# A change to a kernel

A Trainium2 kernel in Tile. Each change is traced through the code before it is run; then its result is given, and at the end why.

## The inputs

From the reference program:

~~~python
kernel_name = 'mk_decoder_postln_d2_seqx_r4_4b9cbd'
~~~

The reference program's inputs, by name, type and shape:

~~~text
x: float32 [8, 256, 256]
ctx_768: float32 [8, 77, 192]
L0_attn_Wq: float32 [256, 256]
L0_attn_Wk: float32 [256, 256]
L0_attn_Wv: float32 [256, 512]
L0_attn_Wg: float32 [256, 512]
L0_attn_gk_w1: float32 [256, 16]
L0_attn_gk_w2: float32 [16, 256]
L0_attn_gk_b2: float32 [256]
L0_attn_g_norm_w: float32 [128]
L0_attn_Wo: float32 [512, 256]
L0_xattn_Wq: float32 [256, 256]
L0_xattn_bq: float32 [256]
L0_xattn_Wkv: float32 [512, 192]
L0_xattn_bkv: float32 [512]
L0_xattn_Wo: float32 [256, 256]
L0_xattn_bo: float32 [256]
L0_ffn_Wg: float32 [256, 8]
L0_ffn_W1: float32 [8, 256, 512]
L0_ffn_W2: float32 [8, 256, 512]
L0_ffn_W3: float32 [8, 512, 256]
L1_attn_Wq: float32 [256, 256]
L1_attn_bq: float32 [256]
L1_attn_Wk: float32 [256, 256]
L1_attn_bk: float32 [256]
L1_attn_Wv: float32 [256, 256]
L1_attn_bv: float32 [256]
L1_attn_Wo: float32 [256, 256]
L1_attn_bo: float32 [256]
L1_xattn_Wq: float32 [256, 256]
L1_xattn_bq: float32 [256]
L1_xattn_Wk: float32 [192, 256]
L1_xattn_bk: float32 [256]
L1_xattn_Wv: float32 [192, 256]
L1_xattn_bv: float32 [256]
L1_xattn_Wo: float32 [256, 256]
L1_xattn_bo: float32 [256]
L1_ffn_gate_w: float32 [8, 256]
L1_ffn_w1: float32 [8, 256, 256]
L1_ffn_b1: float32 [8, 256]
L1_ffn_w2: float32 [8, 256, 256]
L1_ffn_b2: float32 [8, 256]
~~~

## The kernel

This version passes the check below. Parts that the changes do not touch are left out, as marked.

~~~python
from contextlib import ExitStack
import numpy as np
import concourse.bass as bass
import concourse.tile as tile
from concourse import mybir
from concourse._compat import with_exitstack
from concourse.masks import make_identity
F32 = mybir.dt.float32
BF16 = mybir.dt.bfloat16
I32 = mybir.dt.int32
AF = mybir.ActivationFunctionType
ALU = mybir.AluOpType
AX = mybir.AxisListType
PSUM = bass.MemoryType.PSUM
P = 128
B, S, D = 8, 256, 256
NT = B * S
# ... lines 18 to 20 left out
H, DH = 16, 16
GH, DV = 4, 128
NE = 8
FF = 512
CAP = int(1.25 * NT / NE)
NB0 = 2 * NT // P + NE - 1
NBS = 2 * NT // P + NE // 2
NS = -(-CAP // P)
NB1 = NE * NS
EPS = 1e-5
BIG = 1e30
LEAST = 1.8048514e-35
WIDTHS = (1, 2, 4, 8, 16, 32, 64, 128)
# ... lines 34 to 36 left out
def decoder_kernel(ctx: ExitStack, tc: tile.TileContext, a, out):
    nc = tc.nc
    cpool = ctx.enter_context(tc.tile_pool(name="const", bufs=1))
    small = ctx.enter_context(tc.tile_pool(name="small", bufs=4))
    ps = ctx.enter_context(tc.tile_pool(name="ps", bufs=8, space=PSUM))
    dram = ctx.enter_context(tc.tile_pool(name="dram", bufs=1, space=bass.MemoryType.DRAM))
    def mm(dst, pairs):
        n = len(pairs)
        for i, (l, r) in enumerate(pairs):
            nc.tensor.matmul(dst, l, r, start=(i == 0), stop=(i == n - 1))
    def load(pool, name, src, shape, pattern=None, eng=None, **kw):
        t = pool.tile(shape, F32, tag=name, name=name)
        (eng or nc.sync).dma_start(out=t, in_=src.rearrange(pattern, **kw) if pattern else src)
        return t
    def load_k(pool, name, src, n, eng=None):
        return load(pool, name, src, [P, src.shape[0] // P, n], "(c p) n -> p c n", p=P, eng=eng)
    def load_192(pool, name, src, n, eng=None):
        t = pool.tile([P, 2, n], F32, tag=name, name=name)
        (eng or nc.sync).dma_start(out=t[:, 0, :], in_=src[0:P, :])
        (eng or nc.sync).dma_start(out=t[0:DC - P, 1, :], in_=src[P:DC, :])
        return t
    def load_row(pool, name, src):
        n = src.shape[0]
# ... lines 60 to 62 left out
    def load_col(pool, name, src, eng=None):
        return load(pool, name, src, [P, src.shape[0] // P], "(c p) -> p c", eng, p=P)
    ident = cpool.tile([P, P], F32, tag="ident", name="ident")
    make_identity(nc, ident)
    mhalf = cpool.tile([P, GH], F32, tag="mhalf", name="mhalf")
    nc.gpsimd.memset(mhalf, -0.5)
    ones = cpool.tile([P, P], F32, tag="ones", name="ones")
    nc.gpsimd.memset(ones, 1.0)
    x = cpool.tile([P, NC, D], F32, tag="x", name="x")
    xT = cpool.tile([P, 2, NT], F32, tag="xT", name="xT")
    def load_batch(b):
        nc.sync.dma_start(
            out=x[:, 2 * b:2 * b + 2, :],
            in_=a["x"][S * b:S * (b + 1), :].rearrange("(c p) d -> p c d", p=P),
# ... lines 77 to 81 left out
    waiting = {}
    def moments(b, y):
        st = small.tile([P, 2, 6], F32, tag="st2", name="st2")
        mv = small.tile([P, 2, 2], F32, tag="mv2", name="mv2")
        rs = small.tile([P, 2], F32, tag="rs2", name="rs2")
        nm = small.tile([P, 2], F32, tag="nm2", name="nm2")
        for c in range(2):
            nc.vector.bn_stats(st[:, c, :], y[:, c, :])
        for c in range(2):
            nc.vector.bn_aggr(mv[:, c, :], st[:, c, :])
        nc.gpsimd.tensor_scalar(rs, mv[:, :, 1], EPS, None, ALU.add)
        nc.gpsimd.tensor_tensor(rs, rs, mhalf[:, 0:2], ALU.pow)
# ... lines 94 to 99 stand in the diff
            nc.scalar.activation(
                x[:, 2 * b + c, :], y[:, c, :], AF.Identity, bias=nm[:, c:c + 1], scale=rs[:, c:c + 1]
            )
    def add_residual(b, p, res, wk):
        y = wk.tile([P, 2, D], F32, tag="y2", name="y2")
        nc.vector.tensor_tensor(y, p, res, ALU.add)
        moments(b, y)
    def keep_rate(n):
        p = ps.tile([P, 512], F32, tag="ps", name="p_none")
        for i in range(n):
            nc.tensor.matmul(p[:, 0:P], ident, ident, start=True, stop=True)
    def turn_batch(b):
        pt = ps.tile([P, 2, 2, P], F32, tag="ps", name="pt_x")
# ... lines 113 to 115 left out
        nc.scalar.copy(
            xT[:, :, S * b:S * (b + 1)], pt.rearrange("p k c t -> p k (c t)")
# ... lines 118 to 127 left out
    def alternate(first, second):
        n, m = len(first), len(second)
        r = [((k + 1) / n, 0, f) for k, f in enumerate(first)] + [((k + 1) / m, 1, f) for k, f in enumerate(second)]
        return [f for _, _, f in sorted(r, key=lambda e: e[:2])]
    def gla(late_loads):
        back = ExitStack()
        bw = back.enter_context(tc.tile_pool(name="gla_bw", bufs=1, side="right", reuse_waits="tile"))
        bk = back.enter_context(tc.tile_pool(name="gla_bk", bufs=2, side="right", reuse_waits="tile"))
        front = ExitStack()
        wp = front.enter_context(tc.tile_pool(name="gla_w", bufs=1, reuse_waits="tile"))
        gp = front.enter_context(tc.tile_pool(name="gla_g", bufs=2, reuse_waits="tile"))
        wk = front.enter_context(tc.tile_pool(name="gla_wk", bufs=2, reuse_waits="tile"))
        w1 = wp.tile([P, 2, 32], F32, tag="w1", name="w1")
        w2 = wp.tile([64, 256], F32, tag="w2", name="w2")
        one = wp.tile([64, 1], F32, tag="one", name="one")
        nc.vector.memset(w1, 0.0)
        nc.vector.memset(w2, 0.0)
        nc.vector.memset(one, 0.0)
        nc.sync.dma_start(
            out=w1[:, :, 0:16], in_=a["L0_attn_gk_w1"].rearrange("(c p) n -> p c n", p=P)
# ... lines 148 to 150 left out
        for i in range(2):
            nc.gpsimd.dma_start(out=w2[32 * i:32 * i + 16, :], in_=a["L0_attn_gk_w2"])
# ... lines 153 to 164 left out
        def kept(pool, shape, tag, value, n=2):
            r = []
            for i in range(n):
                t = pool.tile(shape, F32, tag=f"{tag}{i}", name=f"{tag}{i}")
                (nc.gpsimd if len(made) % 2 else nc.vector).memset(t, value)
                made.append(t)
                r.append(t)
            return r
# ... lines 173 to 176 left out
        qT, kT, v, gate, bT, po_, on, near_ = {}, {}, {}, {}, {}, {}, {}, {}
        def turn_in(b):
            pt = ps.tile([P, 2, 2, P], F32, tag="ps", name="pt_in")
# ... lines 180 to 186 left out
                p = ps.tile([P, 2, S], F32, tag="ps", name="p_" + name)
# ... lines 188 to 196 left out
            p = ps.tile([P, 2, S], F32, tag="ps", name="p_r")
# ... lines 198 to 203 left out
            z = ps.tile([P, 2, S], F32, tag="ps", name="p_z")
# ... lines 205 to 223 left out
        def levels(b, first, end):
            for l, w in enumerate(WIDTHS[first:end], first):
# ... lines 226 to 230 left out
                for n, d, side in (("q", qls, 1), ("k", kls, 0)):
# ... lines 232 to 234 left out
                    last = w == WIDTHS[-1]
# ... lines 236 to 253 left out
            p = ps.tile([P, 512], F32, tag="ps", name="p_v")
# ... lines 255 to 266 left out
            p = ps.tile([P, 512], F32, tag="ps", name="p_g")
# ... lines 268 to 270 left out
            p = near_[b, c] = [ps.tile([P, 2, NEAR, 32], F32, tag="ps", name="p_near") for _ in range(2)]
# ... lines 272 to 302 left out
            p = [ps.tile([P, 2, 2, P], F32, tag="ps", name="p_far") for _ in range(2)]
# ... lines 304 to 327 left out
            po = ps.tile([P, GH, DV], F32, tag="ps", name="p_o")
# ... lines 329 to 343 left out
            on[b, c] = bk.tile([P, GH, DV], F32, tag="on", name="on")
# ... lines 345 to 351 left out
            pt = ps.tile([P, GH, P], F32, tag="ps", name="pt_o")
# ... lines 353 to 356 left out
        def project(b):
            py = ps.tile([P, 2, D], F32, tag="ps", name="p_y")
# ... lines 359 to 394 left out
        def first():
            p = ps.tile([P, 512], F32, tag="ps", name="p_first")
            for i in range(4):
                nc.tensor.transpose(p[:, i * P:(i + 1) * P], ident, ident)
            t = small.tile([P, 1], F32, tag="first", name="first")
# ... lines 400 to 405 left out
        last = round_of(steps, B - 1)
# ... lines 407 to 417 left out
    class Steps:
        def __init__(self, w, mxs, wk, bk, clamp=None):
# ... lines 420 to 429 left out
            p = ps.tile([P, S], F32, tag="ps", name="p_q")
# ... lines 431 to 440 left out
        def less_max(self, b):
            mx = self.mxs[b % 2]
            p = ps.tile([P, 2, P], BF16, tag="ps", name="p_mx")
# ... lines 444 to 446 left out
            nc.scalar.copy(self.mT[b], p.rearrange("p c q -> p (c q)"))
        def shift(self, b, tiles, t, n):
            for a_ in range(2):
                for j in range(4):
                    r = slice(32 * j, 32 * j + 32)
                    nc.tensor.matmul(
                        tiles[j][0:n, a_, :], chosen[r, 2 * t + a_, 0:n], self.mT[b][r, :],
                        start=False, stop=(a_ == 1), skip_group_check=True,
                    )
        def keep(self, b, h, pv):
            if h == 0:
                self.u[b] = self.bk.tile([P, 4, S], F32, tag="u", name="u")
            nc.scalar.copy(
# ... lines 460 to 462 left out
        def divide(self, b):
            u = self.u.pop(b)
            o = self.o[b] = self.bk.tile([P, 2, H, DH], F32, tag="o", name="o")
            for c in range(2):
                pt = ps.tile([P, H, 32], F32, tag="ps", name="pt_u")
# ... lines 468 to 472 left out
                rc = small.tile([P, H], F32, tag="rc", name="rc")
                nc.vector.reciprocal(rc, pt[:, :, DH])
                nc.vector.tensor_tensor(
                    o[:, c], pt[:, :, 0:DH], rc.unsqueeze(2).broadcast_to([P, H, DH]), ALU.mult
                )
        def residual(self, b):
            if self.bo is None:
                self.y[b] = x[:, 2 * b:2 * b + 2, :]
                return
            xb = self.y[b] = self.bk.tile([P, 2, D], F32, tag="xb", name="xb")
            nc.gpsimd.tensor_tensor(
                xb, x[:, 2 * b:2 * b + 2, :], self.bo.unsqueeze(1).broadcast_to([P, 2, D]), ALU.add
            )
        def turn(self, b):
            o = self.o[b]
            pt = ps.tile([P, 2, 2, P], F32, tag="ps", name="pt_o")
# ... lines 489 to 492 left out
                    )
            oT = self.o[b] = self.bk.tile([P, 2, 2, P], F32, tag="oT", name="oT")
            nc.scalar.copy(oT.rearrange("p c k t -> p (c k t)"), pt.rearrange("p c k t -> p (c k t)"))
        def project(self, b):
            oT = self.o.pop(b)
            py = self.py[b] = ps.tile([P, 2, D], F32, tag="ps", name="p_y")
            for c in range(2):
# ... lines 500 to 505 stand in the diff
        keys = kvp.tile([P, 2, B, 2, KV], F32, tag="keys", name="keys")
        vals = kvp.tile([P, B, H, 32], F32, tag="vals", name="vals")
        nc.gpsimd.memset(vals[:, :, :, DH:32], 1.0)
        def key_part(t, four):
            p = ps.tile([P, 4, KV], F32, tag="ps", name="p_k")
            s = slice(4 * four * KV, 4 * (four + 1) * KV)
            mm(p.rearrange("p b m -> p (b m)"), [
# ... lines 513 to 515 left out
            bs = slice(4 * four, 4 * four + 4)
            nc.scalar.activation(
                keys[:, t, bs, 0, :], p, AF.Identity, bias=bk[:, t:t + 1], scale=half[:, 0:1]
            )
            nc.vector.tensor_scalar(
                keys[:, t, bs, 1, :], p, half[:, 1:2], bk[:, 2 + t:3 + t], ALU.mult, ALU.add
            )
        def value_part(b):
            p = ps.tile([P, D], F32, tag="ps", name="p_v")
            s = slice(b * KV, (b + 1) * KV)
# ... lines 526 to 537 left out
    def xattn(w, given, clamp, route, es):
        context, keys, vals = given
        wk = es.enter_context(tc.tile_pool(name="x_wk", bufs=2, reuse_waits="tile"))
        st = Steps(w, max_buffers(wk), wk, wk, clamp)
        def maxima(b, c):
            tiles = [ps.tile([P, 4, KV], F32, tag="ps", name="p_s") for _ in range(4)]
            for t in range(2):
                for j in range(4):
                    r = slice(32 * j, 32 * j + 32)
# ... lines 547 to 550 left out
            for j, p in enumerate(tiles):
                nc.vector.tensor_reduce(st.less(b)[:, c, j, :], p, AX.X, ALU.max, negate=True)
        weights = {}
        def weigh(b, t):
            tiles = [ps.tile([P, 2, S], F32, tag="ps", name="p_st") for _ in range(4)]
            for i in range(2):
                for j in range(4):
                    r = slice(32 * j, 32 * j + 32)
# ... lines 559 to 572 left out
            pv = ps.tile([P, 2, S], F32, tag="ps", name="p_pv")
# ... lines 574 to 580 left out
        if clamp is None:
            return [
# ... lines 583 to 587 left out
                (st.settle, -1),
# ... lines 589 to 594 left out
                (norm, -1),
# ... lines 596 to 605 left out
            ], [
                (st.turn, -1),
                (st.project, -1),
                (st.settle, -1),
                *route(1, 1)[0:1],
                *route(2, 1)[0:1],
                (norm, -1),
# ... lines 613 to 618 left out
        plain, give = route(3, 0)
        return [
# ... lines 621 to 623 left out
            (norm, -2),
            (weigh, 0, 0),
            (st.project, -1),
            (weigh, 0, 1),
            (clip, 0, 0),
            (maxima, 1, 0),
            (average, 0, 0),
            (clip, 0, 1),
            (maxima, 1, 1),
            (average, 0, 1),
            (st.parts, 1),
# ... lines 635 to 663 stand in the diff
        wkk, bk, wv, bv = w[2:6]
        tk = es.enter_context(tc.tile_pool(name="s_tk", bufs=2, side="right", reuse_waits="tile"))
        kvp = fs.enter_context(tc.tile_pool(name="s_kv", bufs=1, side="right", reuse_waits="tile"))
        wk = fs.enter_context(tc.tile_pool(name="s_wk", bufs=2, side="right", reuse_waits="tile"))
        st = Steps(w, max_buffers(kvp), wk, tk)
        vals = []
        for i in range(2):
            v = kvp.tile([P, 2, H, 32], F32, tag=f"vals{i}", name=f"vals{i}")
            nc.gpsimd.memset(v[:, :, :, DH:32], 1.0)
            vals.append(v)
        kTs, weights = {}, {}
        def keys(b, h):
            if h == 0:
                kTs[b] = wk.tile([P, 2, 2, S], F32, tag="kT", name="kT")
            p = ps.tile([P, S], F32, tag="ps", name="p_k")
            mm(p, [(wkk[:, dc, h * P:(h + 1) * P], xT[:, dc, S * b:S * (b + 1)]) for dc in range(2)])
            for i in range(2):
                nc.scalar.activation(
                    kTs[b][:, h, i, :], p, AF.Identity,
                    bias=bk[:, 2 * i + h:2 * i + h + 1], scale=half[:, i:i + 1],
                )
        def values(b):
            p = ps.tile([P, 2, D], F32, tag="ps", name="p_v")
# ... lines 687 to 694 left out
        def masked(c, name):
            tiles = [ps.tile([P, 2, S], F32, tag="ps", name=name) for _ in range(4)]
            o = slice((1 - c) * P, (2 - c) * P)
            for j in range(4):
                nc.tensor.matmul(
                    tiles[j][:, :, o], identb, masks[:, c, :].unsqueeze(1).broadcast_to([P, 2, P]),
                    start=True, stop=False, skip_group_check=True,
                )
            return tiles
        def maxima(b, c, t):
            tiles = masked(c, "p_s")
            for j in range(4):
                r = slice(32 * j, 32 * j + 32)
                nc.tensor.matmul(
                    tiles[j].rearrange("p a m -> p (a m)"), st.qT[b][r, t, c * P:(c + 1) * P],
                    kTs[b][r, t, :, :].rearrange("p a m -> p (a m)"),
                    start=False, stop=True, skip_group_check=True,
                )
            for j, p in enumerate(tiles):
                nc.vector.tensor_reduce(
                    st.less(b)[:, c, j, 2 * t:2 * t + 2], p, AX.X, ALU.max, negate=True
                )
        def weigh(b, t, c):
            tiles = [ps.tile([P, 2, S], F32, tag="ps", name="p_st") for _ in range(4)]
# ... lines 719 to 741 left out
            pv = ps.tile([P, 2, S], F32, tag="ps", name="p_pv")
# ... lines 743 to 780 left out
    class Route:
        def __init__(self, layer, wg, pool, work):
            self.layer, self.wg, self.pool, self.work = layer, wg, pool, work
            self.rows = dram.tile([NC, 1 if layer else 2, P, D], F32, tag="rows", name="rows")
# ... lines 785 to 800 left out
        def kept(self, shape, tag, dtype=F32):
            return self.pool.tile([P, *shape], dtype, tag=tag, name=tag)
        def temp(self, shape, tag, dtype=F32, **kw):
            return self.work.tile([P, *shape], dtype, tag=tag, name=tag, **kw)
# ... lines 805 to 818 left out
            p = ps.tile([P, 512], F32, tag="ps", name="p_l")
# ... lines 820 to 830 left out
        def rank(self, b):
# ... lines 832 to 841 left out
            shape = [P, n, NE, NE]
# ... lines 843 to 862 left out
            p = self.p[b] = ps.tile([P, 512], F32, tag="ps", name="p_rank")
# ... lines 864 to 870 left out
        def place(self, b):
# ... lines 872 to 877 left out
            if self.layer:
                far = self.temp([4, NE], "far")[:, 0:n]
                last = caps[:, 1, 0:NE].unsqueeze(1).broadcast_to([P, n, NE])
                nc.vector.tensor_tensor(far, pos, last, ALU.is_ge)
                nc.vector.scalar_tensor_tensor(far, far, 8192.0, pos, ALU.mult, ALU.add)
                pos = far
            t = self.temp([2, n, NE], f"t{n}")
            q = self.temp([2, n], f"q{n}")
            for k in range(2):
                nc.vector.tensor_tensor(t[:, k], self.m[:, k, cs, :], pos, ALU.mult)
            nc.vector.tensor_reduce(q, t, AX.X, ALU.add)
            row, blk = self.row[:, :, cs], self.blk[:, :, cs]
            bi = self.temp([2, n], f"bi{n}", I32)
# ... lines 891 to 894 left out
            if self.layer:
                oh = self.oh[b] = self.temp([2, n, P], f"oh{n}", BF16, bufs=1)
                shape = [P, 2, n, NB1]
                ob = self.temp([2, n, NB1], f"ob{n}", BF16, bufs=1)
                nc.vector.tensor_tensor(
                    ob, iota[:, 0:NB1].unsqueeze(1).unsqueeze(1).broadcast_to(shape),
                    blk.unsqueeze(3).broadcast_to(shape), ALU.is_equal,
                )
                o2 = self.ob[b] = self.temp([2, n, 2, NB1], f"o2{n}", BF16, bufs=1)
                nc.vector.tensor_scalar(o2[:, :, :, 0, :], ob, tid[:, 0:1], None, ALU.mult)
                nc.vector.tensor_tensor(
                    o2[:, :, :, 1, :], ob, turns(cs).unsqueeze(3).broadcast_to(shape), ALU.mult
# ... lines 907 to 909 left out
            shape = [P, 2, n, P]
            nc.vector.tensor_tensor(
                oh, iotab.unsqueeze(1).unsqueeze(1).broadcast_to(shape), row.unsqueeze(3).broadcast_to(shape),
                ALU.is_equal,
            )
        def enter(self, b):
            cs = self.chunks(b)
            if cs is None or not self.layer:
                return
            oh, ob = self.oh.pop(b), self.ob.pop(b)
            p = ps.tile([P, 512], F32, tag="ps", name="p_tok")
# ... lines 921 to 924 left out
            nc.vector.scalar_tensor_tensor(
                self.table, p[:, NB1:2 * NB1], float(P), self.table, ALU.mult, ALU.add
            )
            nc.vector.tensor_tensor(self.table, self.table, p[:, 0:NB1], ALU.add)
        def choose(self):
            p = ps.tile([P, 512], F32, tag="ps", name="p_cnt")
            mm(p[:, 0:NE], [(onesb, self.acc[:, NC, :])])
# ... lines 932 to 946 stand in the diff
            sa = self.temp([2, NC], "sa", BF16)
            f = self.first.unsqueeze(1).broadcast_to([P, NC, NE])
            nc.vector.tensor_tensor(own[:, 0], self.sel, f, ALU.mult)
            nc.vector.tensor_tensor(own[:, 1], self.acc[:, 0:NC, :], f, ALU.mult)
            with nc.allow_low_precision("whole numbers up to 16"):
                nc.vector.tensor_reduce(sa, own, AX.X, ALU.add)
            p = ps.tile([P, 512], F32, tag="ps", name="p_rank")
            mm(p[:, 0:NC], [(upper, sa[:, 0]), (onesb, sa[:, 1])])
            q = self.temp([NC], "q")
            blk = self.temp([NC], "blk")
            bi = self.temp([NC], "bi", I32)
            row = self.temp([NC], "row", BF16)
# ... lines 959 to 964 left out
            ob = self.temp([NC, NS], "ob", BF16)
            o2 = self.temp([NC, 2, NS], "o2", BF16)
            shape = [P, NC, NS]
            nc.vector.tensor_tensor(
                ob, iota[:, 0:NS].unsqueeze(1).broadcast_to(shape), blk.unsqueeze(2).broadcast_to(shape), ALU.is_equal
            )
            nc.vector.tensor_scalar(o2[:, :, 0, :], ob, tid[:, 0:1], None, ALU.mult)
            nc.vector.tensor_tensor(
                o2[:, :, 1, :], ob, iota[:, 1:1 + NC].unsqueeze(2).broadcast_to(shape), ALU.mult
            )
            p = ps.tile([P, 512], F32, tag="ps", name="p_tok")
            for h in range(2):
                oh = self.temp([NC // 2, P], "oh", BF16)
                shape = [P, NC // 2, P]
                nc.vector.tensor_tensor(
                    oh, iotab.unsqueeze(1).broadcast_to(shape),
                    row[:, h * (NC // 2):(h + 1) * (NC // 2)].unsqueeze(2).broadcast_to(shape), ALU.is_equal,
                )
                for c in range(NC // 2):
                    nc.tensor.matmul(
# ... lines 985 to 1001 stand in the diff
            nc.vector.tensor_tensor(w, w, self.first.unsqueeze(1).broadcast_to([P, NC, NE]), ALU.mult)
            ws = self.temp([NC], "ws")
            nc.vector.tensor_reduce(ws, w, AX.X, ALU.add)
            pt = ps.tile([P, 512], F32, tag="ps", name="pt_w")
            nc.tensor.transpose(pt[0:NC, 0:P], ws, ident)
            wT = self.temp([P], "wT")
            nc.scalar.copy(wT[0:NC, :], pt[0:NC, 0:P])
            wrows = dram.tile([NT, 1], F32, tag="wrows", name="wrows")
            nc.sync.dma_start(out=wrows.rearrange("(c p) o -> c (p o)", p=P), in_=wT[0:NC, :])
            return wrows
        def plain(self, b):
            moments(b, x[:, 2 * b:2 * b + 2, :])
        def give(self, b):
            y, rs, nm = waiting.pop(b)
            o = self.temp([2, D], "plain", bufs=2)
            for c in range(2):
                nc.scalar.activation(o[:, c, :], y[:, c, :], AF.Identity, bias=nm[:, c:c + 1], scale=rs[:, c:c + 1])
            self.given.append(nc.sync.dma_start(
                out=out[S * b:S * (b + 1), :].rearrange("(c p) d -> p c d", p=P), in_=o
            ))
    def routing(route):
        def steps(i, late):
            return [
# ... lines 1025 to 1027 left out
                [lambda b: route().plain(b), lambda b: route().give(b)],
            ][i]
        return steps
    def turns(cs):
        return iota[:, 1:1 + 2 * NC].rearrange("p (c k) -> p k c", k=2)[:, :, cs]
    def gather(out, table, index):
        nc.gpsimd.indirect_dma_start(
            out=out, out_offset=None, in_=table,
            in_offset=bass.IndirectOffsetOnAxis(ap=index, axis=0),
        )
    def scatter(table, index, rows, sent):
        s = nc.gpsimd.indirect_dma_start(
            out=table, out_offset=bass.IndirectOffsetOnAxis(ap=index, axis=0), in_=rows, in_offset=None,
        )
        for other in sent:
            tc.declare_no_dep(s.ins, other.ins, reason="no two slots go to one place")
        sent.append(s)
    def load_back(z, rows, sent):
        s = nc.sync.dma_start(out=z, in_=rows)
        for other in sent:
            tc.add_manual_dep(
                s.ins, other.ins.name,
                mybir.DependencyInfo(mybir.DependencyClass.Sync, mybir.DependencyReason.DATA),
                reason="any block may have written these rows",
            )
    def returned(ys, n):
# ... lines 1054 to 1071 left out
    def ffn0(r, w1, w2, w3, ys, dump, meanwhile):
        rows = r.rows.rearrange("c k p d -> (c k p) d")
        with ExitStack() as es:
            es.enter_context(tc.manual_schedule(engines=ORDERED - {mybir.EngineType.Pool}))
            gp = es.enter_context(tc.tile_pool(name="f_g", bufs=1, reuse_waits="tile"))
            wk = es.enter_context(tc.tile_pool(name="f_wk", bufs=3, reuse_waits="tile"))
            p = ps.tile([P, 512], F32, tag="ps", name="p_cnt")
# ... lines 1079 to 1086 left out
            before = gp.tile([P, NE, NE], F32, tag="before", name="before")
# ... lines 1088 to 1098 left out
            pt = ps.tile([P, 512], F32, tag="ps", name="p_tok")
# ... lines 1100 to 1117 left out
            tok = gp.tile([P, NB0], I32, tag="tok", name="tok")
# ... lines 1119 to 1125 left out
            be = gp.tile([P, NB0], F32, tag="be", name="be")
# ... lines 1127 to 1151 left out
                pt = ps.tile([P, 512], F32, tag="ps", name="pt_g")
# ... lines 1153 to 1156 left out
            def hidden(i):
                xg = xgs.pop(i)
                e = nc.tensor.value_load(bi[0:1, i:i + 1], min_val=0, max_val=NE - 1)
                u = ps.tile([P, FF], F32, tag="ps", name="p_u")
                v = ps.tile([P, FF], F32, tag="ps", name="p_v")
                for w, p in ((w1, u), (w2, v)):
                    for dc in range(2):
                        nc.tensor.matmul(
                            p, xg[:, dc, :], w[:, bass.ds(e * (2 * FF) + dc * FF, FF)],
# ... lines 1166 to 1171 left out
            def turn_hidden(i):
                h, e = hs.pop(i)
                pt = ps.tile([P, 512], F32, tag="ps", name="pt_h")
                for f in range(4):
                    nc.tensor.transpose(pt[:, f * P:(f + 1) * P], h[:, f * P:(f + 1) * P], ident)
                hT = wk.tile([P, 512], F32, tag="hT", name="hT")
                nc.scalar.copy(hT, pt)
                hTs[i] = hT, e
            def output(i):
                hT, e = hTs.pop(i)
                y = ps.tile([P, D], F32, tag="ps", name="p_y")
                for f in range(4):
                    nc.tensor.matmul(
                        y, hT[:, f * P:(f + 1) * P], w3[:, bass.ds(e * (4 * D) + f * D, D)],
# ... lines 1186 to 1189 left out
                scatter(ys, dst[:, i:i + 1], yo, sent)
            def blocks(first, end):
                for i in range(first - 4, end + 1):
# ... lines 1193 to 1195 left out
                    if i >= 4 and meanwhile:
                        meanwhile.pop(0)()
                    for f, n in ((fetch, i + 4), (hidden, i), (output, i - 1), (turn_hidden, i), (turn_rows, i + 2)):
                        if first <= n < end:
                            f(n)
            blocks(0, NBS)
            n = nc.values_load(used[0:1, 0:1], min_val=1, max_val=NB0)
            with tc.If(n > NBS):
                blocks(NBS, NB0)
            return wgt, sent
    def ffn1(r, b1, b2, b1r, w1, w2, ys, dump):
        rows = r.rows.rearrange("c k p d -> (c k p) d")
        with ExitStack() as es:
            es.enter_context(tc.manual_schedule(engines=ORDERED - {mybir.EngineType.Pool}))
            gp = es.enter_context(tc.tile_pool(name="m_g", bufs=1, reuse_waits="tile"))
            wk = es.enter_context(tc.tile_pool(name="m_wk", bufs=3, reuse_waits="tile"))
# ... lines 1212 to 1239 stand in the diff
                        sums[i][:, k, :], lT[:, f, :], w[:, bass.ds(e * (2 * D) + f * D, D)],
                        start=False, stop=(f == 1), skip_group_check=True,
                    )
            def turned(t, name):
                pt = ps.tile([P, 512], F32, tag="ps", name="pt_" + name)
# ... lines 1245 to 1292 stand in the diff
                s.ins, other.ins.name,
                mybir.DependencyInfo(mybir.DependencyClass.Sync, mybir.DependencyReason.DATA),
                reason="it writes the same rows",
            )
    def all_experts(r, b1, b2, w1, w2, ys, dump, rows):
        with ExitStack() as es:
            gp = es.enter_context(tc.tile_pool(name="a_g", bufs=1, reuse_waits="tile"))
            wk = es.enter_context(tc.tile_pool(name="a_wk", bufs=3, reuse_waits="tile"))
# ... lines 1301 to 1306 left out
            src = gp.tile([P, NB1], I32, tag="src", name="src")
            dst = gp.tile([P, NB1], I32, tag="dst", name="dst")
            none = gp.tile([P, NB1], F32, tag="none", name="none")
            at = gp.tile([P, NB1], F32, tag="at", name="at")
            ch = gp.tile([P, NB1], F32, tag="ch", name="ch")
            nc.vector.tensor_scalar(at, r.table, -float(P), 0.0, ALU.add, ALU.max)
            nc.vector.tensor_scalar(ch, at, 1.0 / (2 * P), 1.0 / (4 * P) - 0.5, ALU.mult, ALU.add)
            nc.vector.tensor_copy(src, ch)
            nc.vector.tensor_copy(ch, src)
            nc.vector.scalar_tensor_tensor(at, ch, -2.0 * P, at, ALU.mult, ALU.add)
            nc.vector.tensor_scalar(none, at, float(P), -float(P), ALU.is_ge, ALU.mult)
            nc.vector.tensor_tensor(at, at, none, ALU.add)
            nc.vector.scalar_tensor_tensor(src, ch, float(P), at, ALU.mult, ALU.add)
            nc.vector.scalar_tensor_tensor(none, r.table, 0.0, dump[:, 0:NB1], ALU.is_equal, ALU.mult)
            nc.vector.scalar_tensor_tensor(dst, r.table, -float(P), none, ALU.add, ALU.add)
            wgt = gp.tile([P, 2, NC], F32, tag="wgt", name="wgt")
            nc.vector.tensor_tensor(r.lg, r.lg, r.keep.unsqueeze(1).broadcast_to([P, NC, NE]), ALU.mult)
# ... lines 1324 to 1326 left out
            nc.vector.tensor_reduce(wgt, t, AX.X, ALU.add)
            sent = []
            for e in range(NE):
                xg = wk.tile([P, 2, NS * P], F32, tag="xgT", name="xgT")
                for i in range(NS):
                    g = wk.tile([P, D], F32, tag="xg", name="xg", bufs=6)
                    gather(g, rows, src[:, NS * e + i:NS * e + i + 1])
                    pt = ps.tile([P, 512], F32, tag="ps", name="pt_g")
                    for dc in range(2):
                        nc.tensor.transpose(pt[:, dc * P:(dc + 1) * P], g[:, dc * P:(dc + 1) * P], ident)
# ... lines 1337 to 1343 stand in the diff
                    nc.scalar.activation(hT[:, f, :], u, AF.Silu, bias=b1[:, e, f:f + 1])
                for i in range(NS):
                    y = ps.tile([P, D], F32, tag="ps", name="p_y")
                    yo = wk.tile([P, D], F32, tag="yo", name="yo", bufs=6)
                    mm(y, [(hT[:, f, i * P:(i + 1) * P], w2[:, e, f, :]) for f in range(2)])
# ... lines 1349 to 1355 stand in the diff
                    m = 2 * b + c
                    for k in range(2):
                        nc.vector.scalar_tensor_tensor(
                            y[:, c, :], z[:, 2 * c + k, :], wgt[:, k, m:m + 1], y[:, c, :] if k else x[:, m, :],
# ... lines 1360 to 1367 stand in the diff
                after(r.given[-1], earlier)
    def attn_weights(pool, n, wide, eng=None):
        lk = load_192 if wide else load_k
        bq = load_col(pool, n + "bq", a[n + "_bq"], eng)
        return (
            load_k(pool, n + "wq", a[n + "_Wq"], D, eng), bq,
            lk(pool, n + "wk", a[n + "_Wk"], D, eng), load_col(pool, n + "bk", a[n + "_bk"], eng),
            lk(pool, n + "wv", a[n + "_Wv"], D, eng), load_row(pool, n + "bv", a[n + "_bv"]),
            load_k(pool, n + "wo", a[n + "_Wo"], D, eng), load_row(pool, n + "bo", a[n + "_bo"]),
# ... lines 1377 to 1385 left out
    ys = dram.tile([2 * NT + P * NB0, D], F32, tag="ys", name="ys")
    right, early = ExitStack(), ExitStack()
    with tc.tile_pool(name="x0_w", bufs=1) as xw:
        lent = {}
        def late_loads():
# ... lines 1391 to 1395 left out
            lent["b1"] = load(aw, "b1", a["L1_ffn_b1"], [P, NE, 2], "e (f p) -> p e f", p=P)
            for n, shape in (("upper", [P, P]), ("iota", [P, P]), ("tid", [P, NC]), ("dump", [P, NB0]),
                             ("half", [P, 2]), ("chosen", [P, 4])):
                lent[n] = load(aw, n, a["c_" + n], shape)
# ... lines 1400 to 1402 left out
        ctxT, tri, wg0, wg1, b1, iota, tid, dump, caps, half = (
            lent[n] for n in ("ctxT", "tri", "wg0", "wg1", "b1", "iota", "tid", "dump", "caps", "half")
# ... lines 1405 to 1407 left out
        nc.vector.tensor_copy(chosen, lent["chosen"].unsqueeze(2).broadcast_to([P, 4, P]))
# ... lines 1409 to 1412 left out
        for t, src in (
            (identb, ident), (onesb, ones), (upper, lent["upper"]), (iotab, iota), (capb[:, 0:2 * NE], caps[:, 0, :]),
# ... lines 1415 to 1434 left out
    with tc.tile_pool(name="ffn0_w", bufs=1, side="right", reuse_waits="tile") as fw:
# ... lines 1436 to 1457 left out
    with ExitStack() as es:
# ... lines 1459 to 1477 left out
        fw = right.enter_context(tc.tile_pool(name="ffn1_w", bufs=1, side="right", reuse_waits="tile"))
# ... lines 1479 to 1483 left out
        b1r = load(fw, "b1r", a["L1_ffn_b1"], [1, NE * D], "(o e) d -> o (e d)", o=1)
        b2 = fw.tile([P, NE, D], F32, tag="b2", name="b2")
# ... lines 1486 to 1517 left out
def _laid_out(inputs):
# ... lines 1519 to 1529 left out
    for n in ("L0_xattn", "L1_xattn", "L1_attn"):
# ... lines 1531 to 1533 left out
        bk = a[n + "_bk"].reshape(H, DH)
# ... lines 1535 to 1553 left out
~~~

## The check

Each version is built for the chip and then run in the instruction-level simulator with its race detector on. The run must end, and the outputs must be finite and agree with the reference within bounds. A version can fail by a data race, a semaphore race, a deadlock, NaN or inf, wrong values, a read of memory that it has not written, or a refusal by the build. The simulator fills memory that was never written with NaN and refuses most reads of bytes that still belong to an earlier tile. Tile gives a tile its slot at its first write; tiles of one tag take their slots in the order in which the code first writes them, while other ready work may be reordered; a deadlock over slots is found when the kernel is built. The race detector takes semaphore waits and drains, with what follows from them, as order. Queue order serves between TensorE's matmuls and transposes, except in the row-tile case below; on another engine it does not order a compute instruction's write after an earlier compute instruction's read, whatever the distance. It also counts as data races, when nothing orders them, two engines on one PSUM bank and 32-partition quadrant, reads included; two matmuls from different row tiles of one tiling mode into one bank and quadrant; and two Pool instructions in which different Q7 cores both read or both write the same 16 partitions, the cores being counted from each operand's start partition. A wait on an engine's compute instruction covers its earlier compute instructions. Most reads of SBUF or PSUM bytes last written under another tensor's name are refused, padding included.

## Change 1, to the kernel above

~~~diff
--- before.py
+++ after.py
@@ -94,6 +94,18 @@
         nc.gpsimd.tensor_scalar(nm, mv[:, :, 0], -1.0, None, ALU.mult)
         nc.gpsimd.tensor_tensor(nm, nm, rs, ALU.mult)
         waiting[b] = y, rs, nm
+    def statistics(y, pool, tag):
+        n = y.shape[1]
+        st = pool.tile([P, n, 6], F32, tag=tag + "st", name="st")
+        mv = pool.tile([P, n, 2], F32, tag=tag + "mv", name="mv")
+        rs = pool.tile([P, n], F32, tag=tag + "rs", name="rs")
+        for c in range(n):
+            nc.vector.bn_stats(st[:, c, :], y[:, c, :])
+        for c in range(n):
+            nc.vector.bn_aggr(mv[:, c, :], st[:, c, :])
+        nc.vector.tensor_scalar(rs, mv[:, :, 1], EPS, None, ALU.add)
+        nc.gpsimd.tensor_tensor(rs, rs, mhalf[:, 0:1].broadcast_to([P, n]), ALU.pow)
+        return mv, rs
     def norm(b):
         y, rs, nm = waiting.pop(b)
         for c in range(2):
@@ -500,6 +512,16 @@
                 mm(py[:, c, :], [(oT[:, c, dc, :], self.wo[:, dc, :]) for dc in range(2)])
         def settle(self, b):
             add_residual(b, self.py.pop(b), self.y.pop(b), self.bk)
+        def settle_now(self, b):
+            y = self.bk.tile([P, 2, D], F32, tag="y2", name="y2")
+            nc.vector.tensor_tensor(y, self.py.pop(b), self.y.pop(b), ALU.add)
+            self.y[b] = y, *statistics(y, self.bk, "n")
+        def norm_now(self, b):
+            y, mv, rs = self.y.pop(b)
+            for c in range(2):
+                nc.vector.tensor_scalar(
+                    x[:, 2 * b + c, :], y[:, c, :], mv[:, c, 0:1], rs[:, c:c + 1], ALU.subtract, ALU.mult
+                )
     def xcontext(w, ctxT, es):
         wkk, bk, wv, bv = w[2:6]
         kvp = es.enter_context(tc.tile_pool(name="x_kv", bufs=1, reuse_waits="tile"))
@@ -635,29 +657,27 @@
             (st.settle, -1),
             (turn_batch, -2),
             (store, -2),
-            (give, -4),
+            (give, -5),
             (st.residual, 0),
             (st.queries, 2, 0),
             (st.divide, 0),
             (logits, -2),
             (rank, -2),
-            (plain, -3),
+            (plain, -4),
         ], [
             (st.turn, B - 1),
             (st.project, B - 1),
-            (st.settle, B - 1),
+            (st.settle_now, B - 1),
             (norm, B - 2),
             (turn_batch, B - 2),
             (store, B - 2),
             (logits, B - 2),
-            (norm, B - 1),
+            (st.norm_now, B - 1),
             (turn_batch, B - 1),
             (store, B - 1),
-            (give, B - 4),
             (rank, B - 2),
-            (plain, B - 3),
+            (give, B - 5),
             (logits, B - 1),
-            (give, B - 3),
             (rank, B - 1),
         ]
     def self_attn(w, masks, bring, add, bias, es, fs):
@@ -932,15 +952,17 @@
             keep = self.keep = self.kept([NE], "keep")
             first = self.first = self.kept([NE], "first")
             prior = self.temp([NE, NE], "prior")
-            n = self.temp([2], "n")
-            self.n = self.kept([2], "ni", I32)
             nc.vector.tensor_scalar(keep, p[:, 0:NE], float(CAP), None, ALU.is_le)
             nc.vector.tensor_tensor(prior, tri, keep.unsqueeze(1).broadcast_to([P, NE, NE]), ALU.mult)
             nc.vector.tensor_reduce(first, prior, AX.X, ALU.add)
             nc.vector.scalar_tensor_tensor(first, first, 0.0, keep, ALU.is_equal, ALU.mult)
-            nc.vector.tensor_tensor(prior[:, 0, :], first, iota[:, 0:NE], ALU.mult)
-            nc.vector.tensor_scalar(prior[:, 1, :], keep, 1.0 / NE, None, ALU.add)
-            nc.vector.tensor_reduce(n, prior[:, 0:2, :], AX.X, ALU.add)
+        def numbers(self):
+            at = self.temp([2, NE], "number")
+            n = self.temp([2], "n")
+            self.n = self.kept([2], "ni", I32)
+            nc.vector.tensor_tensor(at[:, 0, :], self.first, iota[:, 0:NE], ALU.mult)
+            nc.vector.tensor_scalar(at[:, 1, :], self.keep, 1.0 / NE, None, ALU.add)
+            nc.vector.tensor_reduce(n, at, AX.X, ALU.add)
             nc.vector.tensor_copy(self.n, n)
         def slots(self):
             own = self.temp([2, NC, NE], "own", bufs=1)
@@ -985,17 +1007,18 @@
                         p[:, 0:2 * NS], oh[:, c, :], o2[:, h * (NC // 2) + c].rearrange("p i n -> p (i n)"),
                         start=(h + c == 0), stop=(h == 1 and c == NC // 2 - 1),
                     )
+            self.numbers()
             at = self.temp([NS], "at")
             tok = self.kept([NS], "tok", I32)
             nc.vector.tensor_scalar(at, p[:, NS:2 * NS], float(P), -float(P), ALU.mult, ALU.add)
             nc.vector.tensor_tensor(at, at, p[:, 0:NS], ALU.add)
             nc.vector.tensor_scalar(tok, at, 0.0, None, ALU.max)
-            to = self.kept([NS], "to", I32)
+            to = self.to = self.kept([NS], "to", I32)
             none = self.temp([NS], "none")
             def places():
                 nc.vector.tensor_scalar(none, at, 0.0, 4.0 * NT, ALU.is_lt, ALU.mult)
                 nc.vector.tensor_tensor(to, at, none, ALU.add)
-            return tok, to, places
+            return tok, at, places
         def weigh(self):
             w = self.temp([NC, NE], "w")
             nc.vector.tensor_tensor(w, self.lg, self.sel, ALU.mult)
@@ -1212,28 +1235,51 @@
             r.choose()
             unused = gp.tile([P, 1], F32, tag="unused", name="unused")
             nc.scalar.activation(unused, r.lg[:, NC - 1, 0:1], AF.Silu)
-            n = nc.values_load(r.n[0:1, 1:2], min_val=1, max_val=NE)
-            with tc.If(n > 2):
-                all_experts(r, b1, b2, w1, w2, ys, dump, rows)
-            tok, to, places = r.slots()
+            tok, at, places = r.slots()
             own, wts = [], []
             for i in range(NS):
                 own.append(wk.tile([P, D], F32, tag="own", name="own"))
                 gather(own[i], rows, tok[:, i:i + 1])
             wrows = r.weigh()
+            last = slice(2 * B - 8, 2 * B)
+            mv, rs = statistics(x[:, last, :], wk, "p")
             for i in range(NS):
                 wts.append(wk.tile([P, 1], F32, tag="wts", name="wts"))
                 gather(wts[i], wrows, tok[:, i:i + 1])
+            n = nc.values_load(r.n[0:1, 1:2], min_val=1, max_val=NE)
+            with tc.If(n > 2):
+                all_experts(r, b1, b2, w1, w2, ys, dump, rows)
+                nc.vector.memset(at, -1.0)
+                again = statistics(x[:, last, :], wk, "q")
+                nc.vector.tensor_copy(mv, again[0])
+                nc.vector.tensor_copy(rs, again[1])
+            places()
             e = nc.tensor.value_load(r.n[0:1, 0:1], min_val=0, max_val=NE - 1)
             sums = []
             for i in range(NS):
                 p = ps.tile([P, 2, D], F32, tag="ps", name="p_u")
-                for k, b in ((0, b1r), (1, b2.rearrange("p e d -> p (e d)"))):
-                    nc.tensor.matmul(
-                        p[:, k, :], ones[0:1, :], b[0:1, bass.ds(e * D, D)],
-                        start=(k == 0), stop=False, skip_group_check=True,
+                nc.tensor.matmul(
+                    p[:, 0, :], ones[0:1, :], b1r[0:1, bass.ds(e * D, D)], start=True, stop=False,
+                    skip_group_check=True,
+                )
+                sums.append(p)
+            def give(b, eng):
+                o = wk.tile([P, 2, D], F32, tag="plain", name="plain", bufs=4)
+                for c in range(2):
+                    k = 2 * b + c - last.start
+                    if eng is nc.vector:
+                        nc.vector.tensor_scalar(
+                            o[:, c, :], x[:, 2 * b + c, :], mv[:, k, 0:1], rs[:, k:k + 1], ALU.subtract, ALU.mult
+                        )
+                        continue
+                    nm = small.tile([P, 1], F32, tag="nm1", name="nm1")
+                    nc.vector.scalar_tensor_tensor(nm, mv[:, k, 0:1], -1.0, rs[:, k:k + 1], ALU.mult, ALU.mult)
+                    nc.scalar.activation(
+                        o[:, c, :], x[:, 2 * b + c, :], AF.Identity, bias=nm[:, 0:1], scale=rs[:, k:k + 1]
                     )
-                sums.append(p)
+                r.given.append(nc.sync.dma_start(
+                    out=out[S * b:S * (b + 1), :].rearrange("(c p) d -> p c d", p=P), in_=o
+                ))
             def into(k, i, lT, w):
                 for f in range(2):
                     nc.tensor.matmul(
@@ -1245,48 +1291,53 @@
                 for f in range(2):
                     nc.tensor.transpose(pt[:, f * P:(f + 1) * P], t[:, f * P:(f + 1) * P], ident)
                 tT = wk.tile([P, 2, P], F32, tag=name + "T", name=name + "T")
-                (nc.scalar.copy if name == "h" else nc.vector.tensor_copy)(
+                nc.scalar.copy(
                     tT, pt[:, 0:2 * P].rearrange("p (k t) -> p k t", k=2)
                 )
                 return tT
             f1, f2 = (w.rearrange("p e c n -> p (e c n)") for w in (w1, w2))
-            for b in range(B - 2, B):
-                r.plain(b)
             xgT = [turned(own[i], "xg") for i in range(NS)]
             hs = []
             for i in range(NS):
                 into(0, i, xgT[i], f1)
                 hs.append(wk.tile([P, D], F32, tag="h", name="h"))
                 nc.scalar.activation(hs[i], sums[i][:, 0, :], AF.Silu)
-            for b in range(B - 2, B):
-                r.give(b)
+            for b in range(B - 4, B):
+                give(b, nc.scalar if b < B - 3 else nc.vector)
             hT = [turned(hs[i], "h") for i in range(NS)]
             for i in range(NS):
                 into(1, i, hT[i], f2)
-            places()
-            ends = []
+            ends, fixed, own_b = [], [], []
+            ev = nc.vector.value_load(r.n[0:1, 0:1], min_val=0, max_val=NE - 1)
             for i in range(NS):
-                y = wk.tile([P, D], F32, tag="y1", name="y1")
-                st = small.tile([P, 6], F32, tag="st1", name="st1")
-                mv = small.tile([P, 2], F32, tag="mv1", name="mv1")
-                rs = small.tile([P, 1], F32, tag="rs1", name="rs1")
-                nc.vector.scalar_tensor_tensor(y, sums[i][:, 1, :], wts[i][:, 0:1], own[i], ALU.mult, ALU.add)
-                nc.vector.bn_stats(st, y)
-                nc.vector.bn_aggr(mv, st)
-                nc.gpsimd.tensor_scalar(rs, mv[:, 1:2], EPS, None, ALU.add)
-                nc.gpsimd.tensor_tensor(rs, rs, mhalf[:, 0:1], ALU.pow)
-                ends.append((y, mv, rs))
-            fixed = []
-            for i, (y, mv, rs) in enumerate(ends):
-                nc.vector.tensor_scalar(y, y, mv[:, 0:1], rs, ALU.subtract, ALU.mult)
+                t = wk.tile([P, D], F32, tag="own_b", name="own_b")
+                nc.vector.scalar_tensor_tensor(
+                    t, b2.rearrange("p e d -> p (e d)")[:, bass.ds(ev * D, D)], wts[i][:, 0:1], own[i],
+                    ALU.mult, ALU.add,
+                )
+                own_b.append(t)
+            def end(i):
+                y = wk.tile([P, 1, D], F32, tag="y1", name="y1")
+                nc.vector.scalar_tensor_tensor(
+                    y[:, 0, :], sums[i][:, 1, :], wts[i][:, 0:1], own_b[i], ALU.mult, ALU.add
+                )
+                ends.append((y, *statistics(y, small, "e")))
+            def send(i):
+                y, mv, rs = ends[i]
+                nc.vector.tensor_scalar(y[:, 0, :], y[:, 0, :], mv[:, 0, 0:1], rs, ALU.subtract, ALU.mult)
                 s = nc.gpsimd.indirect_dma_start(
-                    out=out, out_offset=bass.IndirectOffsetOnAxis(ap=to[:, i:i + 1], axis=0), in_=y, in_offset=None,
-                    bounds_check=NT - 1, oob_is_err=False,
+                    out=out, out_offset=bass.IndirectOffsetOnAxis(ap=r.to[:, i:i + 1], axis=0), in_=y[:, 0, :],
+                    in_offset=None, bounds_check=NT - 1, oob_is_err=False,
                 )
                 after(s, r.given)
                 for other in fixed:
                     tc.declare_no_dep(s.ins, other.ins, reason="no two slots have one token")
                 fixed.append(s)
+            for i in range(NS + 1):
+                if i < NS:
+                    end(i)
+                if i:
+                    send(i - 1)
     def after(s, others):
         for other in others:
             tc.add_manual_dep(
@@ -1337,7 +1388,7 @@
                     nc.vector.tensor_copy(
                         xg[:, :, i * P:(i + 1) * P], pt[:, 0:2 * P].rearrange("p (k t) -> p k t", k=2)
                     )
-                hT = wk.tile([P, 2, NS * P], F32, tag="hT", name="hT")
+                hT = wk.tile([P, 2, NS * P], F32, tag="hT", name="hT", bufs=2)
                 for f in range(2):
                     u = ps.tile([P, NS * P], F32, tag="ps", name="p_u")
                     mm(u, [(w1[:, e, dc, f * P:(f + 1) * P], xg[:, dc, :]) for dc in range(2)])
@@ -1349,7 +1400,7 @@
                     nc.vector.tensor_tensor(yo, y, b2[:, e, :], ALU.add)
                     scatter(ys, dst[:, NS * e + i:NS * e + i + 1], yo, sent)
             for b in range(B):
-                z = wk.tile([P, 4, D], F32, tag="z", name="z")
+                z = wk.tile([P, 4, D], F32, tag="z", name="z", bufs=2)
                 load_back(z, returned(ys, 2)[b], sent)
                 y = wk.tile([P, 2, D], F32, tag="yc", name="yc")
                 for c in range(2):
@@ -1360,8 +1411,7 @@
                             ALU.mult, ALU.add,
                         )
                 nc.gpsimd.tensor_copy(x[:, 2 * b:2 * b + 2, :], y)
-            nc.vector.memset(r.first, 0.0)
-            for b in range(B - 2):
+            for b in range(B - 4):
                 r.plain(b)
                 earlier = r.given[b:b + 1]
                 r.give(b)
~~~

### Trace

**Step 1. Hunks in order.**
- `statistics(y, pool, tag)`: new helper. It takes `st`, `mv`, `rs` from a given pool; Vector does bn_stats, bn_aggr and add, Pool does pow with `mhalf[:, 0:1].broadcast_to([P, n])`.
- `settle_now`, `norm_now`: last-batch forms; tags `y2`, `nst`, `nmv`, `nrs`; `norm_now` writes x on Vector.
- Cross-attention list: `plain` goes from -3 to -4, `give` from -4 to -5, and the tail is rearranged.
- `numbers` split out of `choose`; new tag `number`.
- `slots` calls `numbers`, keeps `self.to`, returns `at`.
- `ffn1`: the If moves after gathers, `weigh` and statistics; bias b2 leaves PSUM; local `give`; b2 added on Vector through a register slice; end/send pipeline.
- `all_experts`: `hT` and `z` get bufs=2, the memset of `r.first` goes, the last loop covers B - 4.

**Step 2. Is every batch sent exactly once?** B = 8. In round 0, offsets -4 and -5 name no batch. In round 4 `plain(0)` runs, and in round 5 `give(0)`. In round 7 `give(2)` comes first in the list and `plain(3)` last; the tail has `give, B - 5` = `give(3)`. `ffn1` sends `range(B - 4, B)` = 4..7. In the old version the rounds reached `give(3)` and the tail sent 4 and 5, so the counting of rounds agrees. `waiting[3]` is set by `plain(3)`, after `norm(3)` popped its own entry in round 5. All eight batches are covered.

**Step 3. The last batch.** `settle_now(7)` pops `py` and `y`, writes a new `y2` and puts a triple into `self.y[7]`; `norm_now` pops it. `y2` is in `x_wk`, bufs=2: batch 5's tile was read by `norm(5)` in round 7 (offset -2), batch 6's by `norm(B - 2)`. The slot that batch 7 needs is therefore freed by an earlier instruction. `waiting[6]` comes from `settle(6)`. The result `(y - mean) * rs` equals the old Identity with bias and scale. `turn_batch(7)` follows `norm_now(7)`, and Tile supplies the wait.

**Step 4. Are `r.n` and the other values written before they are loaded?** `choose` sets keep and first; `slots` reads `self.first`, then calls `numbers`, which writes both rows of `at` [P,2,8], reduces to `n` and copies to `self.n`. `values_load(r.n[0:1, 1:2])` stands after `r.slots()`. The count row sums keep + 1/8 eight times, giving count + 1 exactly, as before. Nothing in between reads `r.n`.

**Step 5. The If branch after the move.** `all_experts` multiplies `r.lg` by keep, but `r.weigh()` now stands before it, so the multiplication cannot spoil the weights. Without the memset of `r.first`, are the scatter places still discarded? `memset(at, -1.0)` in the branch, then `places()` after it: `none` = 8192, `to` = 8191 > NT - 1 = 2047, so `bounds_check` drops every row. With the branch not taken, an empty slot has at = -128, so to = 8064, also dropped. A real token keeps its number.

x changes in the branch, so `mv` and `rs` for chunks 8..15 go stale; `again = statistics(...)` stands after the copies into x and is copied back into both. Batches 0..3 are resent in the branch, with `earlier = r.given[b:b + 1]`; the first four entries are exactly gives 0..3. Closed by `after(r.given[-1], earlier)`.

**Step 6. Indices and slots in the new give.** `last` = slice(8, 16). For b=4, k=0,1; b=5, k=2,3; b=7, k=6,7; `mv` has n=8. `plain` has bufs=4 for four gives. `nm1` takes 2 of 4 slots, both for batch 4, the only ACT batch. nm = mean * -1 * rs, the right bias. The DMA writes go to disjoint rows of out, and each final scatter has `after(s, r.given)`, called once all gives are in the list.

**Step 7. Does PSUM column half 1 start clean?** `p` is [P,2,256] fp32 = 2048 B, one bank. Only `p[:, 0, :]` gets a start=True matmul, with 128 output partitions. The Trainium skill's PSUM page states that first_mm clears the bits of the whole 2 KiB bank on the written quadrants. `into(0, i)` accumulates onto columns 0..255, and those writes set only those columns' bits. `into(1, i)` with f=0 then finds clear bits in columns 256..511 and overwrites; f=1 adds. Could the first one count as a read of unwritten bytes? Where the bit is clear the matmul overwrites and adds no old data, so no stale value enters. The Silu read of half 0 on ACT precedes `into(1, i)` through `hs` and `hT`, and Tile serializes a same-bank pair of engines.

**Step 8. The b2 term on Vector.** y = sums*w + (b2*w + own), equal to the old (sums + b2)*w + own. Is b2 present on all partitions? `all_experts` adds `b2[:, e, :]` to a [P, D] tile, so the whole tile is meant to be filled; its fill is in left-out lines. `ev` is loaded on Vector and used on Vector, range 0..7, slice end at most 2048. The operands are SBUF tensors from partition 0, so no quadrant mismatch arises. In `end` only sums is a PSUM input, within the one-PSUM-input rule of the skill's PSUM page.

**Step 9. Slots at the end and order.** NS = 3 (CAP 320). `own_b`, `y1`, `h`, `own` have three instances for bufs=3; `est`, `emv`, `ers` have three for four. The order is end 0, end 1, send 0, end 2, send 1, send 2; `send(i)` reads `ends[i]`, always present. Pool's pow reads `rs` written by Vector and Vector reads it back: both are tile dependencies. The operands of Pool's pow here all start at partition 0, so each core keeps its own partitions there. `sums` hold three of eight PSUM slots and are now taken after the If; the three turned tiles per pass fit in five.

**Step 10. Changed pools.** In `ffn1` growth is about 3 KiB for `own_b`, 8 KiB for `plain`, and under 2 KiB for statistics; in the branch `hT` gives back 3 KiB and `z` 4 KiB. The total rests on left-out tiles, so it cannot be formed. For `hT` with two slots, expert e waits for the PE reads of e-2, earlier in order; for `z`, batch b waits for Vector's reads of b-2. Neither makes a cycle.

**Step 11. Weighing.** No fault was found. The riskiest new access is the start=False matmul into `sums[i][:, 1, :]`, closed by the `start=True` matmul on `p[:, 0, :]` that clears the bank's bits. Second is stale statistics after the branch, closed by the two `tensor_copy` lines. What remains open is net SBUF growth of roughly 6 KiB while the branch's pools are alive. The forecast is a pass.

Verdict before the run: it passes the check (chance of passing: 79 in 100).

### Result

The version passed the check. It also gave the right result on a Trainium2 chip.

## Why change 1 passed

A near version deadlocked:

~~~text
DeadlockException: Deadlock detected!
Tile p_rank_12125 (needed by I-12116, BassTileConditionalBlock from kernel.py::1260) is waiting for a slot of tag 'ps' of pool 'ps' (bufs=8); only 3 of that tag's slots are held (by p_u_12060, p_u_12063, p_u_12066), but this control-flow block can't start until as many are free as its body uses.
If the tiles on a line above must be live at the same time, raise bufs= for their tag or give some of them another tag.
  line 1593, in kernel: with tile.TileContext(nc) as tc:
~~~

From that version to this one (the hunks that bear on the fault; one other is left out):

~~~diff
--- before.py
+++ after.py
@@ -1242,14 +1242,4 @@
                 gather(own[i], rows, tok[:, i:i + 1])
             wrows = r.weigh()
-            e = nc.tensor.value_load(r.n[0:1, 0:1], min_val=0, max_val=NE - 1)
-            sums = []
-            for i in range(NS):
-                p = ps.tile([P, 2, D], F32, tag="ps", name="p_u")
-                for k, b in ((0, b1r), (1, b2.rearrange("p e d -> p (e d)"))):
-                    nc.tensor.matmul(
-                        p[:, k, :], ones[0:1, :], b[0:1, bass.ds(e * D, D)],
-                        start=(k == 0), stop=False, skip_group_check=True,
-                    )
-                sums.append(p)
             last = slice(2 * B - 8, 2 * B)
             mv, rs = statistics(x[:, last, :], wk, "p")
@@ -1265,4 +1255,13 @@
                 nc.vector.tensor_copy(rs, again[1])
             places()
+            e = nc.tensor.value_load(r.n[0:1, 0:1], min_val=0, max_val=NE - 1)
+            sums = []
+            for i in range(NS):
+                p = ps.tile([P, 2, D], F32, tag="ps", name="p_u")
+                nc.tensor.matmul(
+                    p[:, 0, :], ones[0:1, :], b1r[0:1, bass.ds(e * D, D)], start=True, stop=False,
+                    skip_group_check=True,
+                )
+                sums.append(p)
             def give(b, eng):
                 o = wk.tile([P, 2, D], F32, tag="plain", name="plain", bufs=4)
~~~

The easiest place to break is the PSUM tag `ps` (bufs=8) around `with tc.If(n > 2):`. The If now stands after the gathers, so any `ps` tile first written before it and read only after it stays held across the block.

The near version did exactly that. It took the three `p_u` tiles of `sums` before the If, and their last uses, the matmuls of `into(0, ...)` and `into(1, ...)` and the read in `end(i)`, come after it. The message names them as the only slots held and states the deciding rule: the block "can't start until as many are free as its body uses". Three held leaves five, so the body must count more than five. The block waits for `p_u` slots, which are freed only by instructions behind the block.

Here `sums = []` and its matmuls follow the If and `places()`, so none of them is held when the block has to start; the kernel before the change also took them after the If. The message's `p_rank` has no printed allocation in the body, so its exact source is unseen.

The smaller `b2` change is safe: `start=True` on `p[:, 0, :]` clears the bank's bits, by the PSUM skill page, so `into(1, ...)` overwrites half 1 first. The x of batches 4 to 7, which the branch rewrites, is covered by the `tensor_copy` lines for `mv` and `rs`; the resent batches 0 to 3 take theirs from `r.plain(b)`.

The trace in hindsight. The forecast was right. Step 9 holds the deciding point, "`sums` hold three of eight PSUM slots and are now taken after the If", but in passing: it states neither that the block must have its body's slots free before starting, nor that the readers of `sums` lie behind it. Step 11 ranks the bits of half 1 as riskiest instead.



The pass settles the SBUF room left open in step 10, and the stale statistics of step 5 as far as the inputs exercise the branch, which is not printed. Step 8 rested on the left-out fill of `b2`, and steps 2 and 3 on the left-out driver of the rounds.

To carry over. When work is moved across a `tc.If`, list each tile of a shared tag first written before the block and read after it, and check that the slots left free cover what the body uses.
